# A change to a kernel

A Trainium2 kernel in raw Bass. Each change is traced through the code before it is run; then its result is given, and at the end why.

## The inputs

From the reference program:

~~~python
kernel_name = 'mk_gnn_ffn_d2_gnn_r16_1f936d'
~~~

The reference program's inputs, by name, type and shape:

~~~text
x: float32 [625, 512]
src: int32 [20000]
dst: int32 [20000]
L0_gnn_W_conv: float32 [512, 128]
L0_gnn_b_conv: float32 [128]
L0_gnn_W_lin: float32 [128, 512]
L0_gnn_b_lin: float32 [512]
L0_ffn_Wa: float32 [3, 160, 160]
L0_ffn_ba: float32 [3, 160]
L0_ffn_Ws: float32 [3, 160, 160]
L0_ffn_bs: float32 [3, 160]
L1_gnn_W: float32 [3, 512, 512]
L1_gnn_b: float32 [3, 512]
L1_ffn_Wr: float32 [15, 512]
L1_ffn_br: float32 [15]
L1_ffn_W1: float32 [16, 512, 2048]
L1_ffn_b1: float32 [16, 2048]
L1_ffn_W2: float32 [16, 2048, 512]
L1_ffn_b2: float32 [16, 512]
~~~

## The kernel

This version passes the check below. Parts that the changes do not touch are left out, as marked.

~~~python
from contextlib import ExitStack
import numpy as np
import concourse.bass as bass
from concourse import mybir
F32 = mybir.dt.float32
BF16 = mybir.dt.bfloat16
F16 = mybir.dt.float16
I32 = mybir.dt.int32
U32 = mybir.dt.uint32
ALU = mybir.AluOpType
ACT = mybir.ActivationFunctionType
AX = mybir.AxisListType
N_NODES, DIM, N_EDGES = 625, 512, 20000
NCH = 5
NC = N_NODES // NCH
KD = DIM // 128
HALF = (N_NODES + 1) // 2
NPAD = 2 * HALF
HALVES = ((0, HALF), (HALF, N_NODES))
EPS = 1e-5
RING = 4
GROUP = RING * NC
EG = N_EDGES // GROUP
# ... lines 24 to 28 left out
GM, GT = 128, GE - 128
CASES = 4
# ... lines 31 to 33 left out
NE, HID = 16, 2048
MH = HID // 128
SA, SB_ = 64, 32
ROWS = SA + SB_
FIXED = 2
MORE = (N_NODES - 1) // SA
MAX_PAIRS = NE // 2 + -(-MORE // 2)
TAB = 2 * MAX_PAIRS
ZROWS = 5 * NCH * ROWS
assert (TAB + 1) * SA + NE * SB_ + SA <= ZROWS
ROUND = 12582912.0
def build(nc, x, src, dst, Wconv, bconv, Wlin, blin, Wa, ba, Ws, bs, Wg, bg, Wr, br, W1, b1, W2, b2, out):
    ctx = ExitStack()
    with ctx:
        ctx.enter_context(nc.allow_non_contiguous_dma(reason="small bias columns"))
        def sb(name, shape, dt=F32):
            return ctx.enter_context(nc.sbuf_tensor(name, shape, dt))
        def sem(name):
            return ctx.enter_context(nc.semaphore(name))
        w1_sb = [sb(f"w1_{b}", [128, KD, HID]) for b in range(2)]
        w2_sb = [sb(f"w2_{b}", [128, MH, DIM]) for b in range(2)]
        xs = sb("xs", [128, NCH, DIM])
        xn = sb("xn", [128, NCH, DIM])
        XT = sb("XT", [128, 4 * NPAD])
        H = sb("H", [128, NCH * DIM])
        FB = sb("FB", [128, 4 * NPAD])
        C = sb("C", [128, NCH, NPAD])
        G = sb("G", [128, KD * DIM])
        ident = sb("ident", [128, 128])
        ones = sb("ones", [128, 16])
        ones16 = sb("ones16", [128, 128], BF16)
# ... lines 65 to 70 stand in the diff
        mv = sb("mv", [128, NCH, 2])
        rstd = sb("rstd", [128, NCH])
        bconv_c = sb("bconv_c", [128, 1])
# ... lines 74 to 81 left out
        small = sb("small", [128, 760])
        gidx = sb("gidx", [128, NCH], U32)
        ranges = sb("ranges", [1, 3, NCH], I32)
        npairs_t = sb("npairs_t", [1, 1], I32)
# ... lines 86 to 92 stand in the diff
        D = H[:, RING * SW // 2:RING * (SW + DW) // 2].bitcast(BF16).rearrange("p (r n) -> p r n", r=RING)
        assert RING * (SW + DW) // 2 <= 1512
        loops = G[:, 0:NCH * NC].bitcast(BF16)
# ... lines 96 to 127 left out
        xT = [H[:, 1536 + b * KD * SA:1536 + (b + 1) * KD * SA].rearrange("p (k s) -> p k s", k=KD) for b in range(2)]
        xTB = H[:, 2048:2048 + KD * SB_].rearrange("p (k s) -> p k s", k=KD)
        hT = FB[:, 0:MH * SA].rearrange("p (m s) -> p m s", m=MH)
# ... lines 131 to 144 stand in the diff
            names = " ".join(f"d{i}" for i in range(len(dims)))
            if len(dims) > 1:
# ... lines 147 to 152 stand in the diff
        s_w1 = [sem(f"w1_in{b}") for b in range(2)]
        s_w2 = [[sem(f"w2_in{b}_{q}") for q in range(4)] for b in range(2)]
        s_xr = [sem(f"tile_rows_in{b}") for b in range(2)]
        s_iota, s_ident, s_rev, s_ones, s_loops, s_winz = (sem(n) for n in
            ("iota_ready", "ident_ready", "rev_ready", "ones_ready", "loops_ready", "win_cleared"))
        s_pool = sem("pool_chain")
        s_zero, s_yz = sem("zeros_ready"), sem("zeros_stored")
        s_dve = sem("dve_chain")
        s_var, s_std, s_ln = sem("var_ready"), sem("std_ready"), sem("layernorm_ready")
        s_tp, s_tpc = sem("transposed"), sem("transposed_copied")
        s_h0, s_h0c = sem("h0_ready"), sem("h0_copied")
        s_onehot, s_used = sem("onehot_ready"), sem("onehot_used")
        s_er, s_mm, s_ecol, s_mmrow, s_range = (sem(n) for n in ("edge_floats", "group_min_max", "edge_columns", "min_max_rows", "ranges_ready"))
        s_near, s_dhot, s_go = sem("square_distances"), sem("target_onehot_ready"), sem("group_start")
        s_blk, s_h0s = sem("block_counted"), sem("h0_scaled")
        s_sq, s_disc, s_ct, s_turned, s_A = (sem(n) for n in
            ("sqrt_degree_ready", "inverse_ready", "block_scaled", "block_turned", "adjacency_ready"))
        s_agg0, s_agg0c, s_lin, s_x1 = sem("agg0_ready"), sem("agg0_copied"), sem("lin_ready"), sem("x1_ready")
# ... lines 171 to 191 stand in the diff
        def rows16(n):
            return ((0, n // 16 * 16), (n // 16 * 16, n))
        n_zero, n_ffnw = [0], [0]
        @block.sync
        def _(sp):
# ... lines 197 to 199 left out
            for a, b in rows16(NC):
                sp.dma_start(xs[a:b, :, :], xv[a:b]).then_inc(s_x, 16)
# ... lines 202 to 211 stand in the diff
            sp.dma_start(br_b[0:NC, :], br.rearrange("(a n) -> a n", a=1).to_broadcast([NC, 15])).then_inc(s_cols, 16)
            for q, (w, b) in enumerate(((Wa, ba), (Ws, bs))):
# ... lines 214 to 239 left out
            for b in range(2):
                for k in range(KD):
                    sp.dma_start(w1_sb[b][:, k, :], W1[b, k * 128:(k + 1) * 128, :]).then_inc(s_w1[b], 16)
                for q in range(4):
                    sp.dma_start(w2_sb[b][:, 4 * q:4 * q + 4, :],
                                 W2[b, q * DIM:(q + 1) * DIM, :].rearrange("(p m) n -> p m n", p=128)).then_inc(s_w2[b][q], 16)
            sp.wait_ge(s_blk, NCH)
            sp.dma_start(blin_b[0:NC, :], blin.rearrange("(a n) -> a n", a=1).to_broadcast([NC, DIM])).then_inc(s_blin, 16)
# ... lines 248 to 250 left out
            for l in range(3):
                if l:
                    sp.wait_ge(s_gh, NCH * l)
                sp.dma_start(Gw, Wg[l].rearrange("(k p) n -> p k n", p=128)).then_inc(s_gw, 16)
                if l == 0:
# ... lines 256 to 261 stand in the diff
            sp.wait_ge(s_table, 1)
            sp.wait_ge(s_scat, 16 * NCH)
            load_rows(1, 1)
            load_rows(0, 2)
            last = sp.value_load(npairs_t[0:1, 0:1], min_val=NE // 2 - 1, max_val=MAX_PAIRS - 1)
            at = sp.value_load(tab[0:1, 1, bass.ds(2 * last, 1)], min_val=0, max_val=ZROWS - ROWS)
            sp.dma_start(xrB, x_dram[bass.ds(at + SA, SB_), :]).then_inc(s_xrB, 16)
            with sp.Fori(0, last) as p:
                for b in range(2):
# ... lines 271 to 280 left out
                    for q in range(4):
                        sp.wait_ge(s_l2, 4 * (done - 1) + q + 1)
                        sp.dma_start(w2_sb[b][:, 4 * q:4 * q + 4, :],
                                     W2[bass.ds(e, 1), q * DIM:(q + 1) * DIM, :].rearrange("a (p m) n -> p (a m) n", p=128)).then_inc(s_w2[b][q], 16)
            for c in range(NCH):
                sp.wait_ge(s_fin, c + 1)
                for i, (a, b) in enumerate(rows16(NC)):
                    sp.dma_start(out[c * NC + a:c * NC + b, :], xs[a:b, c, :]).then_inc(s_out, 16)
            sp.wait_ge(s_out, 16 * 2 * NCH)
        @block.gpsimd
        def _(pool):
            n = [0]
            def link(ins):
                n[0] += 1
# ... lines 295 to 300 stand in the diff
            nc.gpsimd.memset(wr_T[:, :, :], 0.0).then_inc(s_wrz, 1)
            nc.gpsimd.memset(xn[:, :, :], 0.0).then_inc(s_zero, 1)
            link(nc.gpsimd.memset(ident[:, :], 0.0))
            nc.gpsimd.affine_select(out=ident[:, :], in_=ident[:, :], compare_op=ALU.not_equal, fill=1.0, base=0,
                                    pattern=[[-1, 128]], channel_multiplier=1).then_inc(s_ident, 1)
            nc.gpsimd.memset(ones[:, :], 1.0).then_inc(s_ones, 1)
            link(nc.gpsimd.memset(ones16[:, :], 1.0))
            nc.gpsimd.affine_select(out=tri16[:, :], in_=ones16[:, :], compare_op=ALU.is_gt, fill=0.0, base=0,
                                    pattern=[[1, 128]], channel_multiplier=-1).then_inc(s_ones, 1)
            nc.gpsimd.memset(S[:, :, NPAD:SW], 1.0).then_inc(s_ones, 1)
            link(nc.gpsimd.memset(loops[:, :], 0.0))
            nc.gpsimd.affine_select(out=ident16, in_=ident16, compare_op=ALU.not_equal, fill=1.0, base=0,
                                    pattern=[[-1, NC]], channel_multiplier=1).then_inc(s_loops, 1)
            nc.gpsimd.memset(G[:, 1024:1024 + 4 * GE], 0.0).then_inc(s_winz, 1)
# ... lines 315 to 317 left out
            nc.gpsimd.tensor_tensor(xs[0:NC, :, :], xs[0:NC, :, :], xn[0:NC, :, :], ALU.add).then_inc(s_xsum, 1)
            pool.wait_ge(s_keys, 1)
# ... lines 320 to 342 stand in the diff
            def sqrt_var(batches=ALL_CHUNKS):
                for first, end in batches:
                    batch_no[0] += 1
                    act.wait_ge(s_var, batch_no[0])
                    nc.scalar.activation(rstd[0:NC, first:end], rstd[0:NC, first:end], ACT.Sqrt).then_inc(s_std, 1)
            tp_no = [0]
            def copy_chunk(c, bank):
                tp_no[0] += 1
                act.wait_ge(s_tp, tp_no[0])
                nc.scalar.activation(XTn[:, :, c * NC:(c + 1) * NC], P[:, bank, 0:KD * NC].rearrange("p (k n) -> p k n", k=KD),
                                     ACT.Copy).then_inc(s_tpc, 1)
# ... lines 354 to 359 left out
            def target_onehots(t):
                lo_g = act.value_load(ranges[0:1, 0, t:t + 1], min_val=0, max_val=EG - 1)
                length = act.value_load(ranges[0:1, 1, t:t + 1], min_val=1, max_val=EG)
                base = act.value_load(ranges[0:1, 2, t:t + 1], min_val=0, max_val=NCH * EG)
# ... lines 364 to 421 left out
            nc.scalar.activation(y3T[:, HALF:N_NODES], P[0:2 * CASES, 5, 0:N_NODES - HALF], ACT.Identity, bias=b3_c[:, 0:1]).then_inc(s_y3c, 1)
# ... lines 423 to 434 left out
            act.wait_ge(s_lgT, 1)
            nc.scalar.activation(lgT[:, 0:4 * NC], P[:, 7, 0:4 * NC], ACT.Copy).then_inc(s_lgc, 1)
# ... lines 437 to 450 stand in the diff
                    for j in range(8):
                        m, c = 8 * rd + j, 2 * (j % 4) + j // 4
                        g = nc.scalar.activation(hT[:, m, :], P[:, 3 + rd, c * SA:(c + 1) * SA], ACT.Gelu, bias=bT[b][:, m:m + 1])
                        if j % 4 == 3:
                            g.then_inc(s_gelu, 1)
                if more:
                    act.wait_ge(s_hTB, 1)
                    for m in range(MH):
                        c = 4 * (m % 4) + m // 4
                        g = nc.scalar.activation(hTB[:, m, :], P[:, 0, c * SB_:(c + 1) * SB_], ACT.Gelu, bias=bT[b][:, m:m + 1])
# ... lines 461 to 476 stand in the diff
            for b in range(2):
                tile_out(last, b, end=True)
        @block.tensor
        def _(pe):
# ... lines 481 to 485 left out
            for i in range(2):
                for j in range(RING):
                    at = (i * RING + j) * EG
# ... lines 489 to 491 left out
            for i in range(2):
                mm = nc.tensor.matmul(P[0:1, 7, i * EG:(i + 1) * EG], stats[0:EG, 0, i:i + 1], ident[0:EG, 0:EG], start=True, stop=True)
# ... lines 494 to 497 left out
            def count_block(t):
# ... lines 499 to 503 left out
                base = pe.value_load(ranges[0:1, 2, t:t + 1], min_val=0, max_val=NCH * EG)
# ... lines 505 to 638 left out
            with pe.Fori(0, 2) as l:
                for g in range(2 * KD):
                    m, (a, b) = g // 2, HALVES[g % 2]
                    for c in range(NCH):
                        if g == 0:
                            pe.wait_ge(s_ghc, l * NCH + c + 1)
                        mm = nc.tensor.matmul(P[:, (5 + g) % 8, 0:b - a], Hn[0:NC, c, m * 128:(m + 1) * 128], C[0:NC, c, a:b],
# ... lines 646 to 648 left out
            for t in range(NCH):
                for c in range(NCH):
                    if t == 0:
                        pe.wait_ge(s_ghc, 2 * NCH + c + 1)
                    mm = nc.tensor.matmul(P[0:NC, (5 + t) % 8, :], C[0:NC, c, t * NC:(t + 1) * NC], Hn[0:NC, c, :],
                                          start=(c == 0), stop=(c == NCH - 1))
                mm.then_inc(s_ga, 1)
            def logits(bank, a, b):
                for k in range(KD):
                    mm = nc.tensor.matmul(P[32 * k:32 * (k + 1), bank, 0:b - a], wr_T[:, k, :], XTn[:, k, a:b], start=True, stop=True)
# ... lines 659 to 673 left out
            logits(0, 4 * NC, N_NODES)
            pe.wait_ge(s_lgc, 2)
# ... lines 676 to 685 stand in the diff
            for r in range(4):
                t = nc.tensor.transpose(P[:, 5, r * 4 * NE:(r + 1) * 4 * NE], b1_nat.rearrange("p (n r) -> p r n", r=4)[:, r, :], ident[0:4 * NE, 0:4 * NE])
            t.then_inc(s_b1T, 1)
# ... lines 689 to 693 left out
            pe.wait_ge(s_sel, 1)
            for k in range(KD):
                for c in range(NCH):
# ... lines 697 to 707 stand in the diff
                w1b = w1_sb[b][:, :, :].rearrange("p k (q n) -> p k q n", q=4)
                def first_a(h, k):
                    for g in range(2):
                        mm = nc.tensor.matmul(P[g * SA:(g + 1) * SA, h, :], xT[b][:, k, :], w1a[:, k, h, g],
                                              start=(k == 0), stop=(k == KD - 1))
                    if k == KD - 1:
                        mm.then_inc(s_h, 1)
                    elif h == 1:
                        mm.then_inc(s_w1u, 1)
                def first_b(k):
                    for g in range(4):
                        mm = nc.tensor.matmul(P[g * SB_:(g + 1) * SB_, 2, :], xTB[:, k, :], w1b[:, k, g],
                                              start=(k == 0), stop=(k == KD - 1))
                    if k == KD - 1:
                        mm.then_inc(s_hB, 1)
                def turn(to, h):
                    for j in range(4):
                        t = nc.tensor.transpose(P[:, to, j * 128:(j + 1) * 128], h_sb[:, h, j * 128:(j + 1) * 128], ident[:, :])
                    return t
                for k in range(KD):
                    first_a(0, k)
                if more:
                    pe.wait_ge(s_xTBc, 1)
                for k in range(KD):
                    first_a(1, k)
                    if more:
                        first_b(k)
                    if k == 0:
                        pe.wait_ge(s_hc, 2 * i + 1)
# ... lines 737 to 767 stand in the diff
                        mm = second_b(q)
                    mm.then_inc(s_l2B, 1)
            with pe.Fori(0, last) as p:
                for b in range(2):
# ... lines 772 to 781 stand in the diff
            def link(ins):
                n[0] += 1
                ins.then_inc(s_dve, 1)
                dve.wait_ge(s_dve, n[0])
            tt, ts, stt = nc.vector.tensor_tensor, nc.vector.tensor_scalar, nc.vector.scalar_tensor_tensor
            dve.wait_ge(s_edges, 32)
            link(nc.vector.tensor_copy(er, ei))
            dve.sem_inc(s_er, 1)
            nc.vector.tensor_reduce(stats[0:EG, 0, 0:1], er[:, 1, :], AX.X, ALU.min)
            nc.vector.tensor_reduce(stats[0:EG, 0, 1:2], er[:, 1, :], AX.X, ALU.max).then_inc(s_mm, 1)
# ... lines 792 to 797 stand in the diff
            dif, occ = (FB[0:1, 2000 + i * NCH * EG:2000 + (i + 1) * NCH * EG].rearrange("p (t g) -> p t g", g=EG) for i in range(2))
            lo, hi, cnt, cum5 = (small[0:1, 640 + 5 * i:645 + 5 * i] for i in range(4))
# ... lines 800 to 818 left out
            link(nc.vector.tensor_tensor_scan(cum5, ones[0:1, 0:NCH], cnt, 0.0, ALU.mult, ALU.add))
            nc.vector.tensor_copy(ranges[0:1, 0, :], lo)
# ... lines 821 to 826 stand in the diff
                lo_g = dve.value_load(ranges[0:1, 0, t:t + 1], min_val=0, max_val=EG - 1)
                length = dve.value_load(ranges[0:1, 1, t:t + 1], min_val=1, max_val=EG)
                base = dve.value_load(ranges[0:1, 2, t:t + 1], min_val=0, max_val=NCH * EG)
                even = t * NC - t % 2
                with dve.Fori(0, length) as u:
                    for j in range(RING):
                        dve.wait_ge(s_used, (base + u) * RING + j + 1)
# ... lines 834 to 841 left out
            def norm(chunk_ready=None, batches=ALL_CHUNKS):
                for first, end in batches:
                    for c in range(first, end):
                        if chunk_ready:
                            chunk_ready(c)
                        last = nc.vector.bn_stats(stats[0:NC, c, :], xs[0:NC, c, :])
                    link(last)
                    for c in range(first, end):
                        last = nc.vector.bn_aggr(mv[0:NC, c, :], stats[0:NC, c, :])
# ... lines 851 to 951 left out
            for d in range(4):
# ... lines 953 to 958 left out
                else:
                    link(tt(right[:, :, :, 1], level[d][0:NC], here, ALU.mult))
# ... lines 961 to 984 stand in the diff
            link(tt(val[0:NC], rank, cap[0:NC, :].unsqueeze(1).to_broadcast([NC, NCH, NE]), ALU.is_ge))
            link(tt(val[0:NC], val[0:NC], jump[0:NC, :].unsqueeze(1).to_broadcast([NC, NCH, NE]), ALU.mult))
            link(tt(val[0:NC], val[0:NC], home[0:NC, :].unsqueeze(1).to_broadcast([NC, NCH, NE]), ALU.add))
            link(tt(val[0:NC], val[0:NC], rank, ALU.add))
            link(tt(val[0:NC], val[0:NC], leaf[0:NC], ALU.mult))
            link(nc.vector.tensor_reduce(le[0:NC, :], val[0:NC], AX.X, ALU.add))
# ... lines 991 to 1022 stand in the diff
                dve.wait_ge(s_xT, i + 1)
                nc.vector.tensor_copy(xT[b], P[:, 6, 0:KD * SA].rearrange("p (k s) -> p k s", k=KD)).then_inc(s_xTc, 1)
            dve.wait_ge(s_table, 1)
# ... lines 1026 to 1031 stand in the diff
                for t in range(2):
                    dve.wait_ge(s_h, 2 * i + t + 1)
# ... lines 1034 to 1055 stand in the diff
def kernel(**inputs):
    import numpy as _np
    import concourse.bacc as _bacc
# ... lines 1059 to 1070 left out
~~~

## The check

Each version is built for the chip and then run in the instruction-level simulator with its race detector on. The run must end, and the outputs must be finite and agree with the reference within bounds. A version can fail by a data race, a semaphore race, a deadlock, NaN or inf, wrong values, a read of memory that it has not written, or a refusal by the build. The simulator fills memory that was never written with NaN and refuses most reads of bytes that still belong to an earlier tile.

## Change 1, to the kernel above

~~~diff
--- before.py
+++ after.py
@@ -65,6 +65,7 @@
         tri16 = sb("tri16", [128, 128], BF16)
         iota_i = XT[:, 1792:1792 + NPAD].bitcast(I32)
         rev_i = H[:, 1512:1512 + NCH * 64].bitcast(I32)
+        part_i = H[:, 1840:1841].bitcast(I32)
         iota = sb("iota", [128, NPAD], F16)
         rev = sb("rev", [128, NCH, 64], F16)
         stats = sb("stats", [128, NCH, 6])
@@ -86,7 +87,6 @@
         home = small[:, 728:744]
         thr = small[:, 640:656]
         tab = small[0:1, 656:656 + 2 * (TAB + 2)].bitcast(I32).rearrange("p (a t) -> p a t", a=2)
-        lidx = sb("lidx", [128, NCH], U32)
         P = ctx.enter_context(nc.psum_tensor("P", [128, 8, 512], F32))
         sqd = H[:, 1512:1512 + ACT_D * DW // 2].bitcast(BF16).rearrange("p (r n) -> p r n", r=ACT_D)
         S = H[:, 0:RING * SW // 2].bitcast(BF16).rearrange("p (r n) -> p r n", r=RING)
@@ -131,14 +131,18 @@
         hTB = FB[:, MH * SA:MH * ROWS].rearrange("p (m s) -> p m s", m=MH)
         xr = [XT[0:SA, b * DIM:(b + 1) * DIM] for b in range(2)]
         xrB = FB[0:SB_, MH * ROWS:MH * ROWS + DIM]
-        y_sb = [XT[:, 1024 + b * 384:1024 + (b + 1) * 384] for b in range(2)]
+        y_sb = XT[:, 1024:1280]
+        y_sbB = XT[:, 1280:1408]
         sel = XT[:, 1792:1792 + NCH * SA].rearrange("p (c s) -> p c s", c=NCH)
         b1_nat = G[0:4 * NE, 0:DIM]
         b1T = G[:, 512:768]
         bT = [G[:, 768 + b * MH:768 + (b + 1) * MH] for b in range(2)]
-        b2g = C[0:NC, :, 0:DIM]
+        b2_sb = G[0:NE, 1024:1024 + DIM]
+        bsel = G[0:NE, 1536:1536 + SA]
+        maps = C[:, :, :].rearrange("p c n -> p (c n)")
+        key_row, slot_of, slot_ofB = (maps[:, i * NPAD:i * NPAD + N_NODES] for i in range(3))
+        part, part64, part32, part_t = (small[:, 756 + i:757 + i] for i in range(4))
         x_dram = nc.dram_tensor("x_rows", [ZROWS, DIM], F32, kind="Internal").ap()
-        y_dram = nc.dram_tensor("y_rows", [ZROWS, DIM], F32, kind="Internal").ap()
         def sv(at, *dims):
             n = int(np.prod(dims))
             v = small[:, at:at + n]
@@ -147,6 +151,7 @@
                 v = v.rearrange(f"p ({names}) -> p {names}", **{f"d{i}": d for i, d in enumerate(dims)})
             return v
         leaf = sv(150, NCH, NE)
+        keys = sv(716, NCH)
         oh16 = small[:, 230:230 + NCH * NE // 2].bitcast(BF16).rearrange("p (c e) -> p c e", e=NE)
         s_edges, s_x, s_wconv, s_blin, s_cols = (sem(n) for n in ("edges_in", "x_in", "wconv_in", "blin_in", "cols_in"))
         s_wlin, s_ffnw, s_win, s_gw, s_bg2 = (sem(n) for n in ("wlin_in", "ffnw_in", "win_in", "gnnw_in", "bg2_in"))
@@ -171,21 +176,22 @@
         s_feat, s_fT, s_fTc, s_wmid, s_wmidc = (sem(n) for n in ("feat_ready", "featT", "featT_copied", "wmid_T", "wmid_copied"))
         s_fm, s_fd, s_fa, s_y3 = sem("ffn_mm"), sem("ffn_dve_copied"), sem("ffn_act_copied"), sem("ffn_out_ready")
         s_fTz = sem("inputs_cleared")
-        s_keys, s_sel, s_lidx = sem("row_keys_ready"), sem("tile0_selector_ready"), sem("expert_ids_ready")
+        s_keys, s_sel = sem("row_keys_ready"), sem("tile0_selector_ready")
         s_y3c, s_wint = sem("ffn_out_copied"), sem("win_tail_copied")
         s_xsum = sem("x1_plus_norm")
         s_gh, s_ghc, s_ga, s_gac, s_x3 = (sem(n) for n in ("gnn_h", "gnn_h_copied", "gnn_agg", "gnn_agg_copied", "x3_ready"))
         s_lg, s_oh, s_rank, s_table = (sem(n) for n in ("logits", "onehot16", "ranks", "table_ready"))
         s_wrz, s_fold, s_lgT, s_lgc = (sem(n) for n in ("router_cleared", "fold_ready", "logits_by_feature", "logits_copied"))
-        s_scat, s_b2g, s_b1, s_b1T, s_b1Tc, s_x3b = (sem(n) for n in
-            ("rows_scattered", "b2_gathered", "b1_in", "b1_transposed", "b1_copied", "x3_plus_b2"))
+        s_scat, s_b2, s_b1, s_b1T, s_b1Tc = (sem(n) for n in
+            ("rows_scattered", "b2_in", "b1_in", "b1_transposed", "b1_copied"))
+        s_krow, s_slot, s_bsel, s_comb, s_add = (sem(n) for n in
+            ("key_rows", "slot_map_ready", "bias_selector_ready", "rows_combined", "rows_added"))
         s_xT, s_xTc = sem("tile_transposed"), sem("tile_copied")
         s_h, s_hc, s_hT, s_gelu, s_l2 = (sem(n) for n in ("hidden_bank", "hidden_copied", "hidden_transposed", "gelu_done", "expert_out"))
         s_bTc, s_ycp, s_w1u = sem("tile_bias_copied"), sem("y_copied"), sem("w1_rows_used")
         s_xrB, s_xTB, s_xTBc, s_hB, s_hBc, s_hTB, s_geluB, s_l2B = (sem(n) for n in ("more_rows_in", "more_transposed",
             "more_copied", "more_hidden", "more_hidden_copied", "more_hidden_transposed", "more_gelu", "more_out"))
-        s_yst = [sem(f"y_stored{b}") for b in range(2)]
-        s_gat, s_fin, s_out, s_stored = [sem(f"y_gathered{c}") for c in range(NCH)], sem("final_ready"), sem("out_stored"), sem("all_tiles_stored")
+        s_fin, s_out = sem("final_ready"), sem("out_stored")
         block = ctx.enter_context(nc.Block())
         ALL_CHUNKS = ((0, NCH),)
         LAST_CHUNKS = ((0, 3), (3, 4), (4, 5))
@@ -202,10 +208,9 @@
             sp.dma_start(wconv, Wconv.rearrange("(k p) n -> p k n", p=128)).then_inc(s_wconv, 16)
             sp.wait_ge(s_zero, 1)
             blk = ROWS * NCH
-            for rows in (x_dram, y_dram):
-                for at in range(0, ZROWS, blk):
-                    sp.dma_start(rows[at:at + blk, :].rearrange("(p c) n -> p c n", p=ROWS), xn[0:ROWS, :, :]).then_inc(s_yz, 16)
-                    n_zero[0] += 16
+            for at in range(0, ZROWS, blk):
+                sp.dma_start(x_dram[at:at + blk, :].rearrange("(p c) n -> p c n", p=ROWS), xn[0:ROWS, :, :]).then_inc(s_yz, 16)
+                n_zero[0] += 16
             sp.dma_start(bconv_c[:, :], bconv.rearrange("(p a) -> p a", a=1)).then_inc(s_cols, 16)
             for l in range(2):
                 sp.dma_start(bg_c[:, l, :], bg[l, :].rearrange("(k p) -> p k", p=128)).then_inc(s_cols, 16)
@@ -256,6 +261,7 @@
                     sp.dma_start(bg2_b[0:NC, :], bg[2:3, :].to_broadcast([NC, DIM])).then_inc(s_bg2, 16)
             sp.wait_ge(s_gh, NCH * 3)
             sp.dma_start(b1_nat, b1.rearrange("e (q n) -> (e q) n", q=4)).then_inc(s_b1, 16)
+            sp.dma_start(b2_sb, b2).then_inc(s_b2, 16)
             def load_rows(b, i):
                 at = sp.value_load(tab[0:1, 1, bass.ds(i, 1)], min_val=0, max_val=ZROWS - SA)
                 sp.dma_start(xr[b], x_dram[bass.ds(at, SA), :]).then_inc(s_xr[b], 16)
@@ -295,6 +301,7 @@
                 ins.then_inc(s_pool, 1)
                 pool.wait_ge(s_pool, n[0])
             nc.gpsimd.iota(iota_i[:, :], pattern=[[1, NPAD]], base=0, channel_multiplier=0).then_inc(s_iota, 1)
+            nc.gpsimd.iota(part_i, pattern=[[0, 1]], base=0, channel_multiplier=1)
             nc.gpsimd.iota(rev_i, pattern=[[0, NCH * 4], [-1, 16]], base=16, channel_multiplier=0).then_inc(s_rev, 1)
             nc.gpsimd.memset(wnat[:, 4, :], 0.0)
             nc.gpsimd.memset(w3_T[:, :, :], 0.0)
@@ -320,23 +327,6 @@
             for c in range(NCH):
                 nc.gpsimd.indirect_dma_start(out=x_dram[:, :], out_offset=bass.IndirectOffsetOnAxis(ap=gidx[0:NC, c:c + 1], axis=0),
                                              in_=xn[0:NC, c, :], in_offset=None).then_inc(s_scat, 16)
-            pool.wait_ge(s_lidx, 1)
-            for c in range(NCH):
-                nc.gpsimd.indirect_dma_start(out=b2g[:, c, :], out_offset=None, in_=b2,
-                                             in_offset=bass.IndirectOffsetOnAxis(ap=lidx[0:NC, c:c + 1], axis=0)).then_inc(s_b2g, 16)
-            pool.wait_ge(s_b2g, 16 * NCH)
-            nc.gpsimd.tensor_tensor(xs[0:NC, :, :], xs[0:NC, :, :], b2g, ALU.add).then_inc(s_x3b, 1)
-            pool.wait_ge(s_table, 1)
-            last = pool.value_load(npairs_t[0:1, 0:1], min_val=NE // 2 - 1, max_val=MAX_PAIRS - 1)
-            for b in range(2):
-                pool.wait_ge(s_yst[b], 16 * last + (48 if b == 0 else 32))
-            pool.sem_inc(s_stored, 1)
-            pool.wait_ge(s_stored, 1)
-            for c in range(NCH):
-                nc.gpsimd.indirect_dma_start(out=xn[0:NC, c, :], out_offset=None, in_=y_dram[:, :],
-                                             in_offset=bass.IndirectOffsetOnAxis(ap=gidx[0:NC, c:c + 1], axis=0)).then_inc(s_gat[c], 16)
-            for c in range(NCH):
-                pool.wait_ge(s_gat[c], 16)
         @block.scalar
         def _(act):
             batch_no = [0]
@@ -437,14 +427,11 @@
             copy_chunk(4, 6)
             nc.scalar.activation(rstd[0:1, 0:1], ones[0:1, 0:1], ACT.Gelu)
             act.sem_inc(s_ycp, 1)
-            for b in range(2):
-                act.sem_inc(s_yst[b], 16)
             act.wait_ge(s_table, 1)
             last = act.value_load(npairs_t[0:1, 0:1], min_val=NE // 2 - 1, max_val=MAX_PAIRS - 1)
             def tile_out(p, b, end=False):
                 i = 2 * p + b
                 more = end and b == 0
-                at = act.value_load(tab[0:1, 1, bass.ds(i, 1)], min_val=0, max_val=ZROWS - ROWS)
                 act.wait_ge(s_bTc, i + 1)
                 for rd in range(2):
                     act.wait_ge(s_hT, 2 * i + rd + 1)
@@ -461,16 +448,10 @@
                         if m % 4 == 3:
                             g.then_inc(s_geluB, 1)
                 act.wait_ge(s_l2, 4 * i + 4)
-                act.wait_ge(s_yst[b], 16 * p + 16)
                 if more:
                     act.wait_ge(s_l2B, 1)
-                    nc.scalar.activation(y_sb[b][:, 256:384], P[:, 5, 0:128], ACT.Copy)
-                nc.scalar.activation(y_sb[b][:, 0:256], P[:, 7, 0:256], ACT.Copy).then_inc(s_ycp, 1)
-                act.wait_ge(s_ycp, i + 2)
-                act.dma_start(y_dram[bass.ds(at, SA), :].rearrange("s (g n) -> g s n", g=2), y_sb[b][:, 0:256]).then_inc(s_yst[b], 16)
-                if more:
-                    act.dma_start(y_dram[bass.ds(at + SA, SB_), :].rearrange("s (g n) -> g s n", g=4),
-                                  y_sb[b][:, 256:384]).then_inc(s_yst[b], 16)
+                    nc.scalar.activation(y_sbB, P[:, 5, 0:128], ACT.Copy)
+                nc.scalar.activation(y_sb, P[:, 7, 0:256], ACT.Copy).then_inc(s_ycp, 1)
             with act.Fori(0, last) as p:
                 for b in range(2):
                     tile_out(p, b)
@@ -676,10 +657,10 @@
             logit_rows(4).then_inc(s_lg, 1)
             keep_warm(2, xn[0:NC, 0, :], bank=2)
             pe.wait_ge(s_oh, 1)
-            nc.tensor.matmul(P[0:NC, 6, 0:NCH * NE], tri16[0:NC, 0:NC], oh16[0:NC].rearrange("p c e -> p (c e)"),
+            nc.tensor.matmul(P[:, 6, 0:NCH * NE], tri16[0:NC, :], oh16[0:NC].rearrange("p c e -> p (c e)"),
                              start=True, stop=False, skip_group_check=True)
             for j in range(NCH):
-                mm = nc.tensor.matmul(P[0:NC, 6, (j + 1) * NE:(NCH + 1) * NE], ones16[0:NC, 0:NC],
+                mm = nc.tensor.matmul(P[:, 6, (j + 1) * NE:(NCH + 1) * NE], ones16[0:NC, :],
                                       oh16[0:NC, j:j + 1, :].to_broadcast([NC, NCH - j, NE]), start=False, stop=(j == NCH - 1), skip_group_check=True)
             mm.then_inc(s_rank, 1)
             pe.wait_ge(s_b1, 16)
@@ -697,11 +678,31 @@
                     mm = nc.tensor.matmul(P[:, 6, k * SA:(k + 1) * SA], xn[0:NC, c, k * 128:(k + 1) * 128], sel[0:NC, c, :],
                                           start=(c == 0), stop=(c == NCH - 1))
             mm.then_inc(s_xT, 1)
+            for c in range(NCH):
+                mm = nc.tensor.matmul(P[:, 2 + 2 * (c // 4), (c % 4) * NC:(c % 4 + 1) * NC], keys[0:NC, c:c + 1].to_broadcast([NC, 128]),
+                                      ident[0:NC, 0:NC], start=True, stop=True)
+            mm.then_inc(s_krow, 1)
+            pe.wait_ge(s_b2, 16)
             pe.wait_ge(s_table, 1)
             last = pe.value_load(npairs_t[0:1, 0:1], min_val=NE // 2 - 1, max_val=MAX_PAIRS - 1)
+            def combine(c, bank, more=False):
+                for g in range(2):
+                    mm = nc.tensor.matmul(P[0:NC, bank, g * 256:(g + 1) * 256], slot_of[g * SA:(g + 1) * SA, c * NC:(c + 1) * NC],
+                                          y_sb[g * SA:(g + 1) * SA, :], start=True, stop=not more, skip_group_check=more)
+                if more:
+                    for g in range(4):
+                        mm = nc.tensor.matmul(P[0:NC, bank, g * 128:(g + 1) * 128], slot_ofB[g * SB_:(g + 1) * SB_, c * NC:(c + 1) * NC],
+                                              y_sbB[g * SB_:(g + 1) * SB_, :], start=False, stop=True, skip_group_check=True)
+                mm.then_inc(s_comb, 1)
             def tile(p, b, end=False):
                 i = 2 * p + b
                 more = end and b == 0
+                def combine_last(c):
+                    if c == 0:
+                        pe.wait_ge(s_slot, i + 1)
+                        pe.wait_ge(s_ycp, i + 1)
+                    pe.wait_ge(s_add, 5 * i + c + 1)
+                    combine(c, (2, 5)[(b + c) % 2], more=end and b == 1)
                 pe.wait_ge(s_xTc, i + 1)
                 pe.wait_ge(s_w1[b], 16 * KD * (p + 1))
                 w1a = w1_sb[b][:, :, :].rearrange("p k (h g n) -> p k h g n", h=2, g=2)
@@ -737,31 +738,46 @@
                         turn(3, 0).then_inc(s_hT, 1)
                 if not (end and b):
                     pe.wait_ge(s_xr[1 - b], 16 * (p + 1))
+                if not more:
+                    combine_last(0)
+                    combine_last(1)
                 pe.wait_ge(s_hc, 2 * i + 2)
                 turn(4, 1).then_inc(s_hT, 1)
                 if not (end and b):
                     transpose_rows(1 - b)
                 def second_a(q):
                     pe.wait_ge(s_w2[b][q], 16 * (p + 1))
+                    if q == 0:
+                        pe.wait_ge(s_bsel, i + 1)
+                        for g in range(2):
+                            nc.tensor.matmul(P[g * SA:(g + 1) * SA, 7, 0:256], bsel, b2_sb[:, g * 256:(g + 1) * 256], start=True, stop=False)
                     pe.wait_ge(s_gelu, 4 * i + q + 1)
                     for m in range(4 * q, 4 * q + 4):
                         for g in range(2):
                             mm = nc.tensor.matmul(P[g * SA:(g + 1) * SA, 7, 0:256], hT[:, m, :], w2_sb[b][:, m, g * 256:(g + 1) * 256],
-                                                  start=(m == 0), stop=(m == MH - 1))
+                                                  start=False, stop=(m == MH - 1))
                     mm.then_inc(s_l2, 1)
                 def second_b(q):
+                    if q == 0:
+                        for g in range(4):
+                            nc.tensor.matmul(P[g * SB_:(g + 1) * SB_, 5, 0:128], bsel[:, 0:SB_], b2_sb[:, g * 128:(g + 1) * 128], start=True, stop=False)
                     pe.wait_ge(s_geluB, q + 1)
                     for m in range(4 * q, 4 * q + 4):
                         for g in range(4):
                             mm = nc.tensor.matmul(P[g * SB_:(g + 1) * SB_, 5, 0:128], hTB[:, m, :], w2_sb[b][:, m, g * 128:(g + 1) * 128],
-                                                  start=(m == 0), stop=(m == MH - 1))
+                                                  start=False, stop=(m == MH - 1))
                     return mm
                 pe.wait_ge(s_ycp, i + 1)
                 second_a(0)
                 if more:
                     pe.wait_ge(s_hBc, 1)
                     turn(0, 2).then_inc(s_hTB, 1)
+                    combine_last(0)
+                    combine_last(1)
                 for q in range(1, 4):
+                    combine_last(q + 1)
+                    if more and q == 3:
+                        pe.wait_ge(s_add, 5 * i + 6)
                     second_a(q)
                 if more:
                     for q in range(4):
@@ -772,10 +788,15 @@
                     tile(p, b)
             pe.wait_ge(s_xrB, 16)
             for k in range(KD):
-                t = nc.tensor.transpose(P[:, 2, k * SB_:(k + 1) * SB_], xrB[:, k * 128:(k + 1) * 128], ident[0:SB_, 0:SB_])
+                t = nc.tensor.transpose(P[:, 1, k * SB_:(k + 1) * SB_], xrB[:, k * 128:(k + 1) * 128], ident[0:SB_, 0:SB_])
             t.then_inc(s_xTB, 1)
             for b in range(2):
                 tile(last, b, end=True)
+            pe.wait_ge(s_slot, 2 * last + 3)
+            pe.wait_ge(s_ycp, 2 * last + 3)
+            pe.wait_ge(s_add, 10 * last + 12)
+            for c in range(NCH):
+                combine(c, c)
         @block.vector
         def _(dve):
             n = [0]
@@ -792,6 +813,7 @@
             dve.wait_ge(s_iota, 1)
             link(nc.vector.tensor_copy(iota[:, :], iota_i[:, :]))
             dve.wait_ge(s_rev, 1)
+            nc.vector.tensor_copy(part, part_i)
             ts(home, iota[:, 0:NE], float(ROWS), None, ALU.mult)
             nc.vector.tensor_copy(rev[:, :, :].rearrange("p c n -> p (c n)"), rev_i[:, 0:NCH * 64])
             up, down = FB[0:1, 2400:2400 + EG], FB[0:1, 2440:2440 + EG]
@@ -821,6 +843,10 @@
             nc.vector.tensor_copy(ranges[0:1, 1, :], cnt)
             tt(ranges[0:1, 2, :], cum5, cnt, ALU.subtract).then_inc(s_range, 1)
             dve.wait_ge(s_range, 1)
+            link(ts(part_t, part, float(SA), None, ALU.is_ge))
+            link(stt(part64, part_t, -float(SA), part, ALU.mult, ALU.add))
+            link(ts(part_t, part64, float(SB_), None, ALU.is_ge))
+            link(stt(part32, part_t, -float(SB_), part64, ALU.mult, ALU.add))
             dve.sem_inc(s_used, RING)
             dve.sem_inc(s_dhot, ACT_D)
             def onehots(t):
@@ -961,24 +987,24 @@
                     link(tt(right[:, :, :, 0], level[d][0:NC], right[:, :, :, 1], ALU.subtract))
             nc.vector.tensor_copy(oh16[0:NC], leaf[0:NC]).then_inc(s_oh, 1)
             cnt16, top, big, cap, jump, extra = (sv(230 + 16 * i, NE) for i in (3, 4, 5, 6, 7, 8))
-            cmp, val, le = sv(374, NE, MORE), sv(518, NCH, NE), sv(598, NCH)
-            eid, pos, row, one, cmpq = (small[0:1, 374 + 28 * i:374 + 28 * (i + 1)] for i in range(5))
+            cmp, val, le = sv(374, NE, MORE), sv(518, NCH, NE), keys
+            eid, pos, row, one, cmpq = (small[:, 374 + 28 * i:374 + 28 * (i + 1)] for i in range(5))
             cmpo = sv(518, TAB + 2 - NE, NE)
-            more, last2, tmp = small[0:1, 744:750], small[0:1, 750:751], small[0:1, 752:756]
-            ts(thr[0:NC, :], iota[0:NC, 0:16], float(SA), None, ALU.mult)
+            more, last2, tmp = small[:, 744:750], small[:, 750:751], small[:, 752:756]
+            ts(thr[:, :], iota[:, 0:16], float(SA), None, ALU.mult)
             dve.wait_ge(s_rank, 1)
             rank = P[0:NC, 6, 0:NCH * NE].rearrange("p (c e) -> p c e", e=NE)
-            link(nc.vector.tensor_copy(cnt16[0:NC, :], P[0:NC, 6, NCH * NE:(NCH + 1) * NE]))
-            nc.vector.memset(big[0:NC, 0:FIXED], 0.0)
-            link(stt(top[0:NC, FIXED:NE], cnt16[0:NC, FIXED:NE], float(NE), iota[0:NC, FIXED:NE], ALU.mult, ALU.add))
-            link(nc.vector.tensor_reduce(extra[0:NC, 0:1], top[0:NC, FIXED:NE], AX.X, ALU.max))
-            link(ts(big[0:NC, FIXED:NE], top[0:NC, FIXED:NE], extra[0:NC, 0:1], None, ALU.is_equal))
-            link(ts(cap[0:NC, :], big[0:NC, :], float(SB_), float(SA), ALU.mult, ALU.add))
-            link(tt(top[0:NC, :], cnt16[0:NC, :], cap[0:NC, :], ALU.subtract))
-            link(tt(cmp[0:NC], top[0:NC, :].unsqueeze(2).to_broadcast([NC, NE, MORE]),
-                    thr[0:NC, 0:MORE].unsqueeze(1).to_broadcast([NC, NE, MORE]), ALU.is_gt))
-            link(nc.vector.tensor_reduce(extra[0:NC, :], cmp[0:NC], AX.X, ALU.add))
-            link(nc.vector.tensor_tensor_scan(cnt16[0:NC, :], ones[0:NC, 0:NE], extra[0:NC, :], 0.0, ALU.mult, ALU.add))
+            link(nc.vector.tensor_copy(cnt16[:, :], P[:, 6, NCH * NE:(NCH + 1) * NE]))
+            nc.vector.memset(big[:, 0:FIXED], 0.0)
+            link(stt(top[:, FIXED:NE], cnt16[:, FIXED:NE], float(NE), iota[:, FIXED:NE], ALU.mult, ALU.add))
+            link(nc.vector.tensor_reduce(extra[:, 0:1], top[:, FIXED:NE], AX.X, ALU.max))
+            link(ts(big[:, FIXED:NE], top[:, FIXED:NE], extra[:, 0:1], None, ALU.is_equal))
+            link(ts(cap[:, :], big[:, :], float(SB_), float(SA), ALU.mult, ALU.add))
+            link(tt(top[:, :], cnt16[:, :], cap[:, :], ALU.subtract))
+            link(tt(cmp[:], top[:, :].unsqueeze(2).to_broadcast([128, NE, MORE]),
+                    thr[:, 0:MORE].unsqueeze(1).to_broadcast([128, NE, MORE]), ALU.is_gt))
+            link(nc.vector.tensor_reduce(extra[:, :], cmp[:], AX.X, ALU.add))
+            link(nc.vector.tensor_tensor_scan(cnt16[:, :], ones[:, 0:NE], extra[:, :], 0.0, ALU.mult, ALU.add))
             link(stt(jump[0:NC, :], cnt16[0:NC, :], float(NE * ROWS // SA), extra[0:NC, :], ALU.add, ALU.subtract))
             link(stt(jump[0:NC, :], jump[0:NC, :], float(SA), cap[0:NC, :], ALU.mult, ALU.subtract))
             link(tt(jump[0:NC, :], jump[0:NC, :], home[0:NC, :], ALU.subtract))
@@ -991,32 +1017,32 @@
             nc.vector.tensor_copy(gidx[0:NC, :], le[0:NC, :]).then_inc(s_keys, 1)
             tt(sel[0:NC], iota[0:NC, 0:SA].unsqueeze(1).to_broadcast([NC, NCH, SA]),
                le[0:NC, :].unsqueeze(2).to_broadcast([NC, NCH, SA]), ALU.is_equal).then_inc(s_sel, 1)
-            link(tt(val[0:NC], leaf[0:NC], iota[0:NC, 0:NE].unsqueeze(1).to_broadcast([NC, NCH, NE]), ALU.mult))
-            link(nc.vector.tensor_reduce(le[0:NC, :], val[0:NC], AX.X, ALU.add))
-            nc.vector.tensor_copy(lidx[0:NC, :], le[0:NC, :]).then_inc(s_lidx, 1)
-            link(ts(more[0:1, 0:5], iota[0:1, 0:5], 2.0, cnt16[0:1, NE - 1:NE], ALU.mult, ALU.is_lt))
-            link(nc.vector.tensor_reduce(more[0:1, 5:6], more[0:1, 0:5], AX.X, ALU.add))
+            link(ts(more[:, 0:5], iota[:, 0:5], 2.0, cnt16[:, NE - 1:NE], ALU.mult, ALU.is_lt))
+            link(nc.vector.tensor_reduce(more[:, 5:6], more[:, 0:5], AX.X, ALU.add))
             ts(npairs_t[0:1, :], more[0:1, 5:6], float(NE // 2 - 1), None, ALU.add)
-            link(ts(last2, more[0:1, 5:6], 2.0, float(NE - 2), ALU.mult, ALU.add))
-            link(tt(top[0:1, :], big[0:1, :], iota[0:1, 0:NE], ALU.mult))
-            nc.vector.tensor_copy(eid[0:1, 0:NE], iota[0:1, 0:NE])
-            link(nc.vector.tensor_reduce(tmp[0:1, 0:1], top[0:1, :], AX.X, ALU.add))
-            link(tt(cmpo[0:1], cnt16[0:1, :].unsqueeze(1).to_broadcast([1, TAB + 2 - NE, NE]),
-                    iota[0:1, 0:TAB + 2 - NE].unsqueeze(2).to_broadcast([1, TAB + 2 - NE, NE]), ALU.is_le))
-            link(nc.vector.tensor_reduce(eid[0:1, NE:TAB + 2], cmpo[0:1], AX.X, ALU.add))
+            link(ts(last2, more[:, 5:6], 2.0, float(NE - 2), ALU.mult, ALU.add))
+            link(tt(top[:, :], big[:, :], iota[:, 0:NE], ALU.mult))
+            nc.vector.tensor_copy(eid[:, 0:NE], iota[:, 0:NE])
+            link(nc.vector.tensor_reduce(tmp[:, 0:1], top[:, :], AX.X, ALU.add))
+            link(tt(cmpo[:], cnt16[:, :].unsqueeze(1).to_broadcast([128, TAB + 2 - NE, NE]),
+                    iota[:, 0:TAB + 2 - NE].unsqueeze(2).to_broadcast([128, TAB + 2 - NE, NE]), ALU.is_le))
+            link(nc.vector.tensor_reduce(eid[:, NE:TAB + 2], cmpo[:], AX.X, ALU.add))
             link(ts(eid, eid, float(NE - 1), None, ALU.min))
             at2 = cmpq
-            link(ts(at2, iota[0:1, 0:TAB + 2], last2, None, ALU.is_equal))
-            ts(one, iota[0:1, 0:TAB + 2], tmp[0:1, 0:1], None, ALU.is_equal)
+            eidf, slotA, slotB = eid, pos, row
+            link(ts(at2, iota[:, 0:TAB + 2], last2, None, ALU.is_equal))
+            ts(one, iota[:, 0:TAB + 2], tmp[:, 0:1], None, ALU.is_equal)
             link(tt(row, eid, at2, ALU.mult))
-            link(nc.vector.tensor_reduce(tmp[0:1, 1:2], row, AX.X, ALU.add))
+            link(nc.vector.tensor_reduce(tmp[:, 1:2], row, AX.X, ALU.add))
             link(tt(one, one, at2, ALU.subtract))
-            tt(tmp[0:1, 2:3], tmp[0:1, 1:2], tmp[0:1, 0:1], ALU.subtract)
-            link(tt(tmp[0:1, 3:4], last2, tmp[0:1, 0:1], ALU.subtract))
-            link(stt(pos, one, tmp[0:1, 3:4], iota[0:1, 0:TAB + 2], ALU.mult, ALU.add))
-            stt(tab[0:1, 0, :], one, tmp[0:1, 2:3], eid, ALU.mult, ALU.add)
+            tt(tmp[:, 2:3], tmp[:, 1:2], tmp[:, 0:1], ALU.subtract)
+            link(tt(tmp[:, 3:4], last2, tmp[:, 0:1], ALU.subtract))
+            link(stt(pos, one, tmp[:, 3:4], iota[:, 0:TAB + 2], ALU.mult, ALU.add))
+            link(stt(eidf, one, tmp[:, 2:3], eid, ALU.mult, ALU.add))
+            nc.vector.tensor_copy(tab[0:1, 0, :], eidf[0:1, :])
             link(ts(row, pos, float(NE), float(SB_), ALU.min, ALU.mult))
-            stt(tab[0:1, 1, :], pos, float(SA), row, ALU.mult, ALU.add).then_inc(s_table, 1)
+            link(stt(one, pos, float(SA), row, ALU.mult, ALU.add))
+            nc.vector.tensor_copy(tab[0:1, 1, :], one[0:1, :]).then_inc(s_table, 1)
             dve.wait_ge(s_b1T, 1)
             nc.vector.tensor_copy(b1T.rearrange("p (e r) -> p r e", r=4), P[:, 5, 0:256].rearrange("p (r e) -> p r e", r=4)).then_inc(s_b1Tc, 1)
             def copy_inputs(i, b):
@@ -1026,6 +1052,15 @@
             copy_inputs(0, 0)
             dve.wait_ge(s_b1Tc, 1)
             last = dve.value_load(npairs_t[0:1, 0:1], min_val=NE // 2 - 1, max_val=MAX_PAIRS - 1)
+            dve.wait_ge(s_krow, 1)
+            nc.vector.tensor_copy(key_row[:, 0:4 * NC], P[:, 2, 0:4 * NC])
+            link(nc.vector.tensor_copy(key_row[:, 4 * NC:N_NODES], P[:, 4, 0:NC]))
+            ts(slotA, one, part64, None, ALU.add)
+            ts(slotB, one, part32, float(SA), ALU.add, ALU.add)
+            nc.vector.memset(y_sb, 0.0)
+            link(nc.vector.memset(slot_of, 0.0))
+            dve.sem_inc(s_slot, 1)
+            dve.sem_inc(s_add, 2)
             def tile_copies(p, b, end=False):
                 i = 2 * p + b
                 e = dve.value_load(tab[0:1, 0, bass.ds(i, 1)], min_val=0, max_val=NE - 1)
@@ -1034,22 +1069,28 @@
                     nc.vector.tensor_copy(h_sb[:, t, :].rearrange("p (r n) -> p r n", r=4), P[:, t, :].rearrange("p (n r) -> p r n", r=4)).then_inc(s_hc, 1)
                     if t == 0:
                         nc.vector.tensor_copy(bT[b], b1T[:, bass.ds(e * MH, MH)]).then_inc(s_bTc, 1)
+                        ts(bsel, part[0:NE, :].to_broadcast([NE, SA]), eidf[0:NE, bass.ds(i, 1)], None, ALU.is_equal).then_inc(s_bsel, 1)
                 if end and b == 0:
                     dve.wait_ge(s_hB, 1)
                     nc.vector.tensor_copy(h_sb[:, 2, :].rearrange("p (r n) -> p r n", r=4), P[:, 2, :].rearrange("p (n r) -> p r n", r=4)).then_inc(s_hBc, 1)
                 if not (end and b):
                     copy_inputs(i + 1, 1 - b)
+                for c in range(NCH):
+                    dve.wait_ge(s_comb, 5 * i + c + 1)
+                    tt(xs[0:NC, c, :], xs[0:NC, c, :], P[0:NC, (2, 5)[(b + c) % 2], :], ALU.add).then_inc(s_add, 1)
+                if end and b == 0:
+                    ts(slot_ofB, key_row, slotB[:, bass.ds(i, 1)], None, ALU.is_equal)
+                ts(slot_of, key_row, slotA[:, bass.ds(i, 1)], None, ALU.is_equal).then_inc(s_slot, 1)
             with dve.Fori(0, last) as p:
                 for b in range(2):
                     tile_copies(p, b)
             dve.wait_ge(s_xTB, 1)
-            nc.vector.tensor_copy(xTB, P[:, 2, 0:KD * SB_].rearrange("p (k s) -> p k s", k=KD)).then_inc(s_xTBc, 1)
+            nc.vector.tensor_copy(xTB, P[:, 1, 0:KD * SB_].rearrange("p (k s) -> p k s", k=KD)).then_inc(s_xTBc, 1)
             for b in range(2):
                 tile_copies(last, b, end=True)
-            dve.wait_ge(s_x3b, 1)
             for c in range(NCH):
-                dve.wait_ge(s_gat[c], 16)
-                tt(xs[0:NC, c, :], xs[0:NC, c, :], xn[0:NC, c, :], ALU.add).then_inc(s_fin, 1)
+                dve.wait_ge(s_comb, 10 * last + 11 + c)
+                tt(xs[0:NC, c, :], xs[0:NC, c, :], P[0:NC, c, :], ALU.add).then_inc(s_fin, 1)
 _INS = ["x", "src", "dst", "L0_gnn_W_conv", "L0_gnn_b_conv", "L0_gnn_W_lin", "L0_gnn_b_lin", "L0_ffn_Wa", "L0_ffn_ba",
         "L0_ffn_Ws", "L0_ffn_bs", "L1_gnn_W", "L1_gnn_b", "L1_ffn_Wr", "L1_ffn_br", "L1_ffn_W1", "L1_ffn_b1",
         "L1_ffn_W2", "L1_ffn_b2"]
~~~

### Trace

1. The diff in order, without judgement.
- `part_i` is H column 1840. `lidx` goes.
- `y_sb` becomes one 256-column buffer in XT, and `y_sbB` holds 128 columns at XT 1280.
- `b2_sb` and `bsel` are in G. `key_row`, `slot_of` and `slot_ofB` lie over C. `part` to `part_t` are small 756..759, and `keys` is small 716..720. `y_dram` goes.
- Semaphores: `s_lidx`, `s_b2g`, `s_x3b`, `s_yst`, `s_gat`, `s_stored` go; `s_b2`, `s_krow`, `s_slot`, `s_bsel`, `s_comb`, `s_add` come.
- sync: only `x_dram` is zeroed, and b2 is loaded. gpsimd: a `part_i` iota comes, and the b2 and y gathers go.
- scalar: no y stores. tensor: rank over 128 partitions, key rows in banks 2 and 4, `combine` in banks 2/5, bias matmuls in 7 and 5, xTB transpose in bank 1, five final combines.
- vector: tables on 128 partitions, slot maps, and adds from PSUM.

2. Space in `small`. MORE = 624//64 = 9, MAX_PAIRS = 8+5 = 13, TAB = 26. `tab` takes 656..711, `keys` 716..720, `home` 728..743, `tmp` 752..755. The last `part_t` is 759 of 760. `cmpo` is 12*16 = 192 floats from 518, up to 709, over the old `le` at 598. The move of `le` to 716 is what keeps the keys alive for PE. The overlap with `tab` is in time order: `tab` is copied after the reduce of `cmpo`.

3. Is `part_i` ready at `nc.vector.tensor_copy(part, part_i)`? Its iota has no increment, but the next iota raises `s_rev`. Each Pool core takes its own partitions in order, and completion needs all eight cores, so `dve.wait_ge(s_rev, 1)` covers it. Column 1840 is past rev's 1512+320 = 1832.

4. Are all 128 partitions of the tables written? The rank matmuls now write `P[:, 6, ...]` from `tri16[0:NC, :]` and `ones16[0:NC, :]`. `iota`, `ones` and `thr` are full height, and `big` is memset over 0:2 and filled over 2:16. Columns 80..95 are reached only with start=False, after one start=True cleared the bank's bits, so they are overwritten first and then added to.

5. Semaphore counts. `s_slot` starts at 1 and gains 1 per tile, as does `s_ycp`; `s_add` starts at 2 and gains 5.
- Tile 0: c=0 waits `s_add` 1, c=1 waits 2, both met. c=2 waits 3, one add. DVE reaches that add after `copy_inputs(1, 1)`, whose transposes PE issued before.
- A middle tile i: c needs 5i+c-1 adds, so the combine two back in the same bank is read. Banks for b=0 are 2,5,2,5,2 and for b=1 are 5,2,5,2,5, alternating across the seam.
- End: `s_slot` 2*last+3, `s_ycp` 2*last+3, `s_add` 10*last+12 = 2+5*(2*last+2); DVE waits `s_comb` 10*last+11+c after 10*last+10 tile combines. All match, and no cycle appears.

6. Bank 2 in the extended tile. `first_b` writes bank 2, while the former tile's c=3 add may still be reading it. PE waits `s_xTBc`, and DVE gives that after every add of the loop. `combine_last(0)` follows `pe.wait_ge(s_hBc, 1)`, so the hidden copy has left bank 2. Ordered.

7. Bank 5 in the same tile. `second_b` comes after `s_add` 5i+6, meaning 5i+4 adds, so c=3 in bank 5 has been read. The next tile's c=0 goes to bank 5 and waits `s_ycp`, which the ACT copy raises after its copy from bank 5. Held.

8. Reuse of y and the maps. ACT writes `y_sb` after `s_l2` 4i+4, which follows the c=4 combine of that tile on PE. `y_sbB` is written in tile (last,0) and read in (last,1). DVE rewrites `slot_of` after `s_comb` 5i+5. Initial zeros of `y_sb` come before the linked memset of `slot_of`. `bsel` is rewritten after the next tile's first `s_h`, later than both bias matmuls. These close.

9. The xTB transpose in bank 1: the former tile waited `s_hc` 2i+2, and `first_a(1, ...)` waits `s_xTBc`. `b2_sb` lands after `s_gh` 15 and PE waits `s_b2`. The key matmul follows `s_sel`, later on DVE than the keys.

10. Bias groups: in bank 7 g=0 covers partitions 0..63 and g=1 64..127, so each start=True clears other quadrants. In bank 5 the four starts lie in one quadrant each. No group loses its sum.

11. Now `combine` in the same way. Its output is `P[0:NC, bank, g * 256:(g + 1) * 256]`: both g share partitions 0..124 and one 2 KiB bank, in different columns. Both have `start=True`. The Trainium skill's PSUM page says that a first matmul clears the written bits over the whole bank in the quadrants it writes. With more=False nothing is added afterwards, so clearing g=0's bits costs nothing and its data stays.

12. With more=True, in tile (last,1), is anything added afterwards? Yes: `slot_ofB` matmuls with `start=False` go to columns 0:128, 128:256, 256:384, 384:512.
- A, g=0: bits of 0:256 set, data written.
- A, g=1: start=True clears all 512 bits, then sets 256:512.
- B, g=0 and 1: bits of 0:256 are clear, so the outputs overwrite A's sum.
- B, g=2 and 3: bits set, added as meant.
So columns 0..255 keep only the SB_ rows. `skip_group_check=more` turns the check of this off.

13. Does the lost half hold live data? Tile (last,0) is the one swapped to carry the largest expert: its first 64 slots are in `slot_of`, and only the excess is in `slot_ofB`. With 625 nodes over 16 experts the largest has at least tens of rows. For these nodes B gives zero, so `tt(xs[0:NC, c, :], ..., ALU.add)` adds zero in 256 columns. The values are finite, missing the expert's output and its b2. All five chunks have this.

14. The two g matmuls of `combine` also read different row halves (0..63 and 64..127) and write one bank × quadrant. The page says that row tiles may collide there on the chip. Whether the simulator counts two in-order PE instructions as a conflict is not stated, so this ranks as possible. The pages give no width rule broken by the zero-step `keys` operand.

15. Weighing. Synchronisation counts close, the memory is written before it is read, and no cycle appears. The certain fault, on every schedule, is the cleared bits in the extended combine: half the output columns of the biggest expert's first 64 nodes miss their expert result. The row-tile collision comes second. The forecast is finite but wrong values.

Verdict before the run: it gives wrong values (chance of passing: 8 in 100).

### Result

The version failed with a data race.

~~~text
PsumBankConflict: PSUM bank conflict (core 0): PE WRITE(P) and the earlier PE WRITE(P) both use PSUM bank 2, partitions 0-31, and nothing orders them: the earlier instruction is PE instruction #823 and engine PE is only synchronized with PE instructions through #810. PSUM collision: two Tensor Engine matmuls from different row tiles (stationary operands at SBUF partitions 0 and 64, tiling mode 64x128) write the same PSUM bank quadrant (partitions 0-124 and 0-124) without ordering. The PE array runs different row tiles of one tiling mode concurrently; on trn2 this is NRT error 1004 (PSUM_COLLISION) at 4 or more fp32 columns per matmul and silently wrong sums at 1-2 columns.
Prior Instruction I-2011 :  PE Matmult wait:S[rows_added]>=R[PE_tmp_2008] out=[dt.float32@P_set+1024:[[4096, 125], [1, 256]]] in=[dt.float32@XT_set+1024:[[2504, 64], [1, 256]], dt.float32@C_set+626:[[3130, 64], [1, 125]]] start_tensor_calc=True stop_tensor_calc=True tile_size=(64, 128) tile_position=(0, 0) 
Current Instruction I-2012 :  PE Matmult out=[dt.float32@P_set+1280:[[4096, 125], [1, 256]]] in=[dt.float32@XT_set+161280:[[2504, 64], [1, 256]], dt.float32@C_set+200946:[[3130, 64], [1, 125]]] start_tensor_calc=True stop_tensor_calc=True tile_size=(64, 128) tile_position=(64, 0)  update:S[rows_combined]++1
~~~

## Trying a fix

Step 14 found it: I-2011 and I-2012 are the g=0 and g=1 matmuls of `combine`, row tiles 0 and 64, both in bank 2. The `slot_ofB` matmuls repeat it. A repair needs one row tile per write; full-height, zero-padded y also removes step 12's cleared bits.

~~~diff
--- before.py
+++ after.py
@@ -132,6 +132,6 @@
         xr = [XT[0:SA, b * DIM:(b + 1) * DIM] for b in range(2)]
         xrB = FB[0:SB_, MH * ROWS:MH * ROWS + DIM]
-        y_sb = XT[:, 1024:1280]
-        y_sbB = XT[:, 1280:1408]
+        y_sb = XT[:, 1024:1024 + DIM]
+        y_sbB = C[:, 3, 0:DIM]
         sel = XT[:, 1792:1792 + NCH * SA].rearrange("p (c s) -> p c s", c=NCH)
         b1_nat = G[0:4 * NE, 0:DIM]
@@ -451,6 +451,9 @@
                 if more:
                     act.wait_ge(s_l2B, 1)
-                    nc.scalar.activation(y_sbB, P[:, 5, 0:128], ACT.Copy)
-                nc.scalar.activation(y_sb, P[:, 7, 0:256], ACT.Copy).then_inc(s_ycp, 1)
+                    for g in range(4):
+                        nc.scalar.activation(y_sbB[g * SB_:(g + 1) * SB_, g * 128:(g + 1) * 128], P[g * SB_:(g + 1) * SB_, 5, 0:128], ACT.Copy)
+                for g in range(2):
+                    y = nc.scalar.activation(y_sb[g * SA:(g + 1) * SA, g * 256:(g + 1) * 256], P[g * SA:(g + 1) * SA, 7, 0:256], ACT.Copy)
+                y.then_inc(s_ycp, 1)
             with act.Fori(0, last) as p:
                 for b in range(2):
@@ -687,11 +690,7 @@
             last = pe.value_load(npairs_t[0:1, 0:1], min_val=NE // 2 - 1, max_val=MAX_PAIRS - 1)
             def combine(c, bank, more=False):
-                for g in range(2):
-                    mm = nc.tensor.matmul(P[0:NC, bank, g * 256:(g + 1) * 256], slot_of[g * SA:(g + 1) * SA, c * NC:(c + 1) * NC],
-                                          y_sb[g * SA:(g + 1) * SA, :], start=True, stop=not more, skip_group_check=more)
+                mm = nc.tensor.matmul(P[0:NC, bank, :], slot_of[:, c * NC:(c + 1) * NC], y_sb, start=True, stop=not more)
                 if more:
-                    for g in range(4):
-                        mm = nc.tensor.matmul(P[0:NC, bank, g * 128:(g + 1) * 128], slot_ofB[g * SB_:(g + 1) * SB_, c * NC:(c + 1) * NC],
-                                              y_sbB[g * SB_:(g + 1) * SB_, :], start=False, stop=True, skip_group_check=True)
+                    mm = nc.tensor.matmul(P[0:NC, bank, :], slot_ofB[:, c * NC:(c + 1) * NC], y_sbB, start=False, stop=True)
                 mm.then_inc(s_comb, 1)
             def tile(p, b, end=False):
@@ -1059,4 +1058,5 @@
             ts(slotB, one, part32, float(SA), ALU.add, ALU.add)
             nc.vector.memset(y_sb, 0.0)
+            nc.vector.memset(y_sbB, 0.0)
             link(nc.vector.memset(slot_of, 0.0))
             dve.sem_inc(s_slot, 1)
~~~

Each `combine` matmul now contracts all 128 partitions, so no two row tiles meet. ACT fills only the diagonal blocks; the zeros elsewhere keep the halves apart. One start covers the whole bank before the `slot_ofB` add. Space: XT 1024..1535 lies below `sel`; C chunk 3 starts at 1878, past the maps' 1877. Semaphore counts are unchanged. The remaining risk is a later fault the first hid, in left-out aliases or the extended tile; passing is more likely than not. Chance of passing: 77 in 100.

The patched version passed the check.

The pass confirms the cure: each `combine` matmul spans 128 partitions, so no row tiles pair up, and one start per `combine` also closes step 12's fault. The try's "A repair needs one row tile per write" is too strict: a wait between the row tiles, or a bank for each, would also end the collision. Dropping `skip_group_check` brings the check back there. Given up are the compact y layout and the half-height and quarter-height matmuls of `combine`; zeros fill the rest. The wider buffers rest on left-out uses of XT and C. The patched version was not run on a chip.

## Why change 1 failed

The deciding rule is in the message and in the Trainium skill's PSUM page: TensorE writes from different row tiles of one tiling mode into one bank × quadrant collide, and software must order them. `s_add` guards against the DVE reader, not one matmul against the other.

Before the change there was no `combine`: the rows went through `y_dram` and were gathered by `gidx`. A chip would be harmed too: at 256 columns the page gives error 1004.

The trace in hindsight. Step 14 went wrong. It had the right pair, but said "Whether the simulator counts two in-order PE instructions as a conflict is not stated, so this ranks as possible." The PSUM page gives the collision as measured, and the TensorE page says that tiles in distinct row groups run concurrently, so issue order on PE is not enough.

The order of events was also missed. The pair occurs in every `combine`, the loop's included, while step 12's fault needs more=True, in tile (last,1), near the end. Step 15 therefore ranked a later fault above an earlier one. Steps 13 and 15 also misname the expert: `big` is zero over 0:FIXED, so tile (last,0) carries the largest of experts 2 to 15, which need not be the largest of all, and the count of "at least tens of rows" does not follow for it.

Step 12's cleared bits follow from the page, but the failing run stopped before that point, so their effect was not seen.

To carry over. When matmuls on partition slices of SBUF (64-row or 32-row stationary operands) are added, check that no two different row tiles of one tiling mode write the same PSUM bank and quadrant without a wait between them; disjoint columns and PE program order do not separate them.
